# A change to a kernel

A Trainium2 kernel in raw Bass for eight cores. Each change is traced through the code before it is run; then its result is given, and at the end why.

## The inputs

From the reference program:

~~~python
kernel_name = 'mk_recurrent_d1_jaxref_1024_8ab2b6'
def setup_inputs(seed: int = 0):
    np.random.seed(seed)
    _w = jnp.asarray
    def _L0_attn_setup():
        import jax, jax.numpy as jnp
        import numpy as np
        D_MODEL = 1024
        NUM_HEADS = 16
        D_K = D_MODEL // NUM_HEADS
        ROPE_THETA = 10000.0
        def _apply_rope(t):
            S, dk = (t.shape[-2], t.shape[-1])
            inv_freq = 1.0 / ROPE_THETA ** (jnp.arange(0, dk, 2) / dk)
            angles = jnp.outer(jnp.arange(S), inv_freq)
            cos = jnp.repeat(jnp.cos(angles), 2, axis=-1).astype(t.dtype)
            sin = jnp.repeat(jnp.sin(angles), 2, axis=-1).astype(t.dtype)
            t_even = t[..., 0::2]
            t_odd = t[..., 1::2]
            t_rot = jnp.stack([-t_odd, t_even], axis=-1).reshape(t.shape)
            return t * cos + t_rot * sin
        key = jax.random.key(seed)
        kx, kq, kk, kv, ko = jax.random.split(key, 5)
        B, S = (4, 2048)
        std = (2.0 / (D_MODEL + D_MODEL)) ** 0.5
        def w(k):
            return jax.random.truncated_normal(k, -3.0, 3.0, (D_MODEL, D_MODEL), jnp.float32) * std
        return {'x': jax.random.normal(kx, (B, S, D_MODEL), jnp.float32), 'Wq': w(kq), 'Wk': w(kk), 'Wv': w(kv), 'Wo': w(ko)}
    _L0_attn_in = _L0_attn_setup()
    def _L0_ffn_setup():
        import jax, jax.numpy as jnp
        import numpy as np
        B, S, H, F, G = (8, 2048, 1024, 4096, 128)
        EPS = 1e-05
        def _dequant(q, scales, g):
            K, N = q.shape
            w = (q.astype(jnp.float32) - 128.0).reshape(K // g, g, N) * scales[:, None, :]
            return w.reshape(K, N)
        key = jax.random.key(seed)
        ks = jax.random.split(key, 8)
        x = jax.random.normal(ks[0], (B, S, H), dtype=jnp.float32)
        ln_gamma = jnp.ones((H,), jnp.float32)
        ln_beta = jnp.zeros((H,), jnp.float32)
        fc1_q = jax.random.randint(ks[1], (H, F), 0, 256, dtype=jnp.int32)
        fc2_q = jax.random.randint(ks[2], (F, H), 0, 256, dtype=jnp.int32)
        fc1_scales = jax.random.uniform(ks[3], (H // G, F), jnp.float32) * 0.02 + 0.001
        fc2_scales = jax.random.uniform(ks[4], (F // G, H), jnp.float32) * 0.02 + 0.001
        fc1_bias = jax.random.normal(ks[5], (F,), jnp.float32) * 0.02
        fc2_bias = jax.random.normal(ks[6], (H,), jnp.float32) * 0.02
        return {'x': x, 'ln_gamma': ln_gamma, 'ln_beta': ln_beta, 'fc1_q': fc1_q, 'fc1_scales': fc1_scales, 'fc1_bias': fc1_bias, 'fc2_q': fc2_q, 'fc2_scales': fc2_scales, 'fc2_bias': fc2_bias}
    _L0_ffn_in = _L0_ffn_setup()
    _d = {
        "L0_attn_x": _L0_attn_in["x"],
        "L0_attn_Wq": _L0_attn_in["Wq"],
        "L0_attn_Wk": _L0_attn_in["Wk"],
        "L0_attn_Wv": _L0_attn_in["Wv"],
        "L0_attn_Wo": _L0_attn_in["Wo"],
        "L0_ffn_ln_gamma": _L0_ffn_in["ln_gamma"],
        "L0_ffn_ln_beta": _L0_ffn_in["ln_beta"],
        "L0_ffn_fc1_q": _L0_ffn_in["fc1_q"],
        "L0_ffn_fc1_scales": _L0_ffn_in["fc1_scales"],
        "L0_ffn_fc1_bias": _L0_ffn_in["fc1_bias"],
        "L0_ffn_fc2_q": _L0_ffn_in["fc2_q"],
        "L0_ffn_fc2_scales": _L0_ffn_in["fc2_scales"],
        "L0_ffn_fc2_bias": _L0_ffn_in["fc2_bias"],
    }
    _x0 = _d["L0_attn_x"]
    _d["L0_attn_x"] = jax.random.normal(jax.random.fold_in(jax.random.key(seed), 1), (8, 2048, 1024), dtype=_x0.dtype)
    del _x0
    return _d
~~~

## The kernel

This version passes the check below. Parts that the changes do not touch are left out, as marked.

~~~python
import numpy as np
import ml_dtypes
from contextlib import ExitStack
import concourse.bass as bass
import concourse.mybir as mybir
from concourse.bass_utils import run_bass_kernel_spmd
F32 = mybir.dt.float32
BF16 = mybir.dt.bfloat16
I32 = mybir.dt.int32
AF = mybir.ActivationFunctionType
ALU = mybir.AluOpType
AX = mybir.AxisListType
S = 2048
D = 1024
H = 16
DK = 64
F = 4096
NT = S // 128
NCH = D // 128
NFC = F // 128
NP = H // 2
EPS = 1e-5
LN8 = float(np.log(0.125))
BASE = 16896
TOP = 229344
class Eng:
    def __init__(self, sem):
        self.sem = sem
        self.n = 0
        self.items = []
        self.seen = {}
    def do(self, fn):
        self.items.append(fn)
    def tick(self, fn):
        self.n += 1
        self.items.append(lambda e: fn(e).then_inc(self.sem, 1))
        return (self.sem, self.n)
    def wait(self, *toks):
        for tok in toks:
            if tok is None:
                continue
            sem, v = tok
            if self.seen.get(sem.num, 0) >= v:
                continue
            self.seen[sem.num] = v
            self.items.append(lambda e, sem=sem, v=v: e.wait_ge(sem, v))
    def dma(self, slot, out, in_):
        slot.n += 16
        self.items.append(lambda e: e.dma_start(out=out, in_=in_).then_inc(slot.sem, 16))
        return (slot.sem, slot.n)
class Slot:
    def __init__(self, sem):
        self.sem = sem
        self.n = 0
def fap(t, dims, offset=0):
    return bass.AP(t, offset, [[t.shape[1], 128]] + [list(d) for d in dims])
def build_nc():
    nc = bass.Bass("TRN2", target_bir_lowering=False)
    nc.sbuf_base = TOP
    x_d = nc.dram_tensor("x", [S, D], F32, kind="ExternalInput")
    wq_d = nc.dram_tensor("wq", [NP * 128, D], F32, kind="ExternalInput")
    wk_d = nc.dram_tensor("wk", [NP * 128, D], F32, kind="ExternalInput")
    wv_d = nc.dram_tensor("wv", [D, D], F32, kind="ExternalInput")
    wo_d = nc.dram_tensor("wo", [D, D], F32, kind="ExternalInput")
    gam_d = nc.dram_tensor("ln_gamma", [128, NCH], F32, kind="ExternalInput")
    bet_d = nc.dram_tensor("ln_beta", [128, NCH], F32, kind="ExternalInput")
    q1_d = nc.dram_tensor("fc1_q", [NFC * 128, D], I32, kind="ExternalInput")
    s1_d = nc.dram_tensor("fc1_scales", [NFC, D], F32, kind="ExternalInput")
    b1_d = nc.dram_tensor("fc1_bias", [128, NFC], F32, kind="ExternalInput")
    q2_d = nc.dram_tensor("fc2_q", [F, D], I32, kind="ExternalInput")
    s2_d = nc.dram_tensor("fc2_scales", [NFC, D], F32, kind="ExternalInput")
    b2_d = nc.dram_tensor("fc2_bias", [D], F32, kind="ExternalInput")
    ths_d = nc.dram_tensor("ths", [128, S], F32, kind="ExternalInput")
    thc_d = nc.dram_tensor("thc", [128, S], F32, kind="ExternalInput")
    idn_d = nc.dram_tensor("ident", [128, 128], F32, kind="ExternalInput")
    msk_d = nc.dram_tensor("cmask", [128, 128], F32, kind="ExternalInput")
    out_d = nc.dram_tensor("out", [S, D], F32, kind="ExternalOutput")
    y_d = nc.dram_tensor("y_spill", [8 * 128, NFC * 256], BF16, kind="Internal")
    w1_d = nc.dram_tensor("w1_deq", [NFC * 128, D], BF16, kind="Internal")
    w2_d = nc.dram_tensor("w2_deq", [F, D], BF16, kind="Internal")
    l_d = nc.dram_tensor("l_rows", [32 * 4, 512], F32, kind="Internal")
    r_d = nc.dram_tensor("r_rows", [32 * 2, 512], F32, kind="Internal")
    g2_d = nc.dram_tensor("g2_row", [16, 128], F32, kind="Internal")
    def at(name, cols, dt, off):
        return nc.alloc_sbuf_tensor_at(name, [128, cols], dt, offset=off).ap().tensor
    pos = [BASE]
    def const(name, cols, dt, size):
        off = pos[0]
        pos[0] += (cols * size + 31) // 32 * 32
        return at(name, cols, dt, off)
# ... lines 91 to 97 left out
    ones32 = const("ones32", 32, BF16, 2)
# ... lines 99 to 112 left out
    lr = [const(f"lr{i}", 16, F32, 4) for i in range(3)]
    rr = [const(f"rr{i}", 16, F32, 4) for i in range(3)]
    def region(size):
        off = pos[0]
        pos[0] += size
        assert pos[0] <= TOP, pos[0]
        return off
    RA, RB, RC = region(32768), region(32768), region(32768)
    RD = region(16384)
    RE = region(20480)
    RF = region(12288)
    RG = region(18432)
    RH = region(8192)
    RI = region(8192)
    RK = region(20480)
    xn = at("xn", NCH * S, BF16, RA)
    v_tm = at("v_tm", NT * D, BF16, RB)
    o_fm = at("o_fm", NP * S, BF16, RC)
# ... lines 131 to 134 left out
    pbuf = [at(f"pb{i}", 1024, BF16, RF + 2048 * i) for i in range(6)]
    sol = [at(f"sol{i}", 1024, F32, RG + 4096 * i) for i in range(3)]
    rrep = [at(f"rrep{i}", 512, F32, RG + 12288 + 2048 * i) for i in range(3)]
    wqk = [[at(f"wqk{i}{j}", 1024, BF16, RH + 4096 * i + 2048 * j) for j in range(2)] for i in range(2)]
    cos_t = at("cos_t", S, BF16, RI)
    sin_t = at("sin_t", S, BF16, RI + 4096)
# ... lines 141 to 145 left out
    wv = at("wv_sb", NCH * D, BF16, RC)
    ths = at("ths_sb", S, F32, RG)
    thc = at("thc_sb", S, F32, RG + 8192)
# ... lines 149 to 158 left out
    with ExitStack() as es:
        def sem(name):
            return es.enter_context(nc.semaphore(name))
        PE, VE, SC, GP, SP = (Eng(sem(n)) for n in ("cPE", "cVE", "cSC", "cGP", "cSP"))
        def slot(name):
            return Slot(sem(name))
        ps = [es.enter_context(nc.psum_tensor(f"ps{i}", [128, 1024], F32)) for i in range(4)]
        fb = [ps[3][:, 0:512], ps[3][:, 512:1024]]
# ... lines 167 to 169 left out
        sl_wv = [slot(f"sWV{i}") for i in range(NCH)]
        sl_w = [slot(f"sW{i}") for i in range(2)]
        sl_sw = [slot(f"sSW{i}") for i in range(2)]
        sl_l = [slot(f"sL{i}") for i in range(3)]
        sl_lr = [slot(f"sLR{i}") for i in range(3)]
        sl_r = [slot(f"sR{i}") for i in range(3)]
        sl_rb = [slot(f"sRB{i}") for i in range(3)]
# ... lines 177 to 186 left out
        now = [0]
        put_off = []
        def later(n, fn):
            put_off.append((now[0] + n, fn))
        def step():
            now[0] += 1
            due = [p for p in put_off if p[0] <= now[0]]
            for p in due:
                put_off.remove(p)
            for p in due:
                p[1]()
        t_c = None
# ... lines 199 to 201 left out
        GP.do(lambda e: e.memset(ones32[:], 1.0))
# ... lines 203 to 205 left out
        t_eps = GP.tick(lambda e: e.memset(eps[:], EPS))
        GP.wait(t_eps)
        GP.do(lambda e: e.memset(hsel[0:64, 0:1], 1.0))
        t_gp0 = GP.tick(lambda e: e.memset(hsel[64:128, 1:2], 1.0))
        def load_wqk(m, wait=None):
            GP.wait(wait)
            GP.dma(sl_w[m % 2], wqk[m % 2][0][:], wq_d[128 * m:128 * (m + 1), :])
            return GP.dma(sl_w[m % 2], wqk[m % 2][1][:], wk_d[128 * m:128 * (m + 1), :])
        t_wqk = {0: load_wqk(0)}
        t_x = {0: (sl_x[0].sem, 16)}
        t_xn, t_T, t_ev, t_ag, t_r1 = {}, {}, {}, {}, {}
        def load_x(t):
            if t >= 4:
                SP.wait(t_xn[t - 4])
            t_x[t] = SP.dma(sl_x[t % 4], xbuf[t % 4][:], x_d[128 * t:128 * (t + 1), :])
# ... lines 221 to 233 left out
        def norm(t):
            xb, xo = xbuf[t % 4], xnb[t % 2]
            VE.wait(t_r1[t], t_T.get(t - 2))
            t_xn[t] = VE.tick(lambda e: e.tensor_scalar(
                xo[:], xb[:], mv[:, 2 * t:2 * t + 1], r1[:, t:t + 1], ALU.subtract, ALU.mult))
        def transp(t):
            xo = xnb[t % 2]
            pt = fb[t % 2].bitcast(BF16)
            PE.wait(t_xn[t], t_idn, t_ev.get(t - 2))
            for fc in range(NCH):
                fn = (lambda fc: lambda e: e.transpose(
                    pt[:, 128 * fc:128 * (fc + 1)], xo[:, 128 * fc:128 * (fc + 1)], idn[:]))(fc)
                if fc < NCH - 1:
                    PE.do(fn)
                else:
                    t_T[t] = PE.tick(fn)
            SC.wait(t_T[t])
            t_ev[t] = SC.tick(lambda e: e.activation(
                fap(xn, [[S, NCH], [1, 128]], offset=128 * t),
                pt.rearrange("p (a b) -> p a b", b=128), AF.Copy))
        f_free = {0: None, 1: None}
        f_next = [0]
        t_raw, t_sq, t_nq, t_swap, t_rope = {}, {}, {}, {}, {}
# ... lines 257 to 259 left out
        t_nm, t_neg, t_row, t_stb, t_trn = {}, {}, {}, {}, {}
        def take_bank():
            b = f_next[0] % 2
            f_next[0] += 1
            PE.wait(f_free[b])
            return b
        def unit(m, j, tg, bank=None, free=None):
            state = {}
            def one(fc):
                if fc == 0:
                    if bank is None:
                        state["b"] = take_bank()
                        state["p"] = fb[state["b"]]
                    else:
                        PE.wait(free)
                        state["p"] = bank
                    PE.wait(t_wqk[m], t_ev[4 * tg + 3])
                p = state["p"]
                w = wqk[m % 2][j]
                fn = (lambda e: e.matmul(p, w[:, 128 * fc:128 * (fc + 1)],
                                         xn[:, S * fc + 512 * tg:S * fc + 512 * (tg + 1)],
                                         start=(fc == 0), stop=(fc == NCH - 1)))
                if fc < NCH - 1:
                    PE.do(fn)
                    return
                tok = PE.tick(fn)
                t_unit[(m, j, tg)] = tok
                VE.wait(tok, t_rope.get((m - 1, j)))
                t_raw[(m, j, tg)] = VE.tick(lambda e: e.tensor_copy(raw[j][:, 512 * tg:512 * (tg + 1)], p))
                if bank is None:
                    f_free[state["b"]] = t_raw[(m, j, tg)]
                if tg == 3:
                    swap(m, j)
                    square(m, j)
                    later(2, lambda: rope(m, j))
                    if j == 1 and m + 2 < NP:
                        t_wqk[m + 2] = load_wqk(m + 2, tok)
            return [(1.0, (lambda fc: lambda: one(fc))(fc)) for fc in range(NCH)]
        def swap(m, j):
            SP.wait(t_raw[(m, j, 3)], t_rope.get((m - 1, j)))
            for a, b in ((0, 32), (32, 0), (64, 96), (96, 64)):
                t_swap[(m, j)] = SP.dma(sl_sw[j], swp[j][a:a + 32, :], raw[j][b:b + 32, :])
        def square(m, j):
            VE.wait(t_raw[(m, j, 3)], t_sqf[0])
            t_sq[(m, j)] = VE.tick(lambda e: e.tensor_mul(sq[:], raw[j][:], raw[j][:]))
        def norm_mm(m, j):
            b = take_bank()
            PE.wait(t_sq[(m, j)], t_gp0)
            for tg in range(4):
                fn = (lambda tg: lambda e: e.matmul(
                    ps[3][32 * tg:32 * (tg + 1), 512 * b:512 * (b + 1)], hsel[:],
                    sq[:, 512 * tg:512 * (tg + 1)], start=True, stop=True,
                    tile_position=(0, 32 * tg), skip_group_check=True))(tg)
                if tg < 3:
                    PE.do(fn)
                else:
                    tok = PE.tick(fn)
            t_sqf[0] = tok
            VE.wait(tok)
            if j == 0:
                VE.wait(t_trn.get(m - 1))
            t_nm[(m, j)] = VE.tick(lambda e: e.reduce_max(nm[:, j:j + 1], fb[b], axis=AX.X))
            f_free[b] = t_nm[(m, j)]
        def bound_rows(m):
            b = take_bank()
            PE.wait(t_nm[(m, 0)], t_nm[(m, 1)], t_c)
            PE.do(lambda e: e.transpose(ps[3][0:1, 512 * b:512 * b + 128], nm[:, 0:1], idn_f[:]))
            tok = PE.tick(lambda e: e.transpose(ps[3][0:1, 512 * b + 128:512 * b + 256], nm[:, 1:2], idn_f[:]))
            t_trn[m] = tok
            VE.wait(tok)
            tok = VE.tick(lambda e: e.reduce_max(
                nm2[0:1, 0:2], ps[3][0:1, 512 * b:512 * b + 256].rearrange("p (a b) -> p a b", b=128), axis=AX.X))
            f_free[b] = tok
            VE.wait(tok)
            tok = VE.tick(lambda e: e.tensor_scalar(
                nm2[0:1, 2:3], nm2[0:1, 0:1], nm2[0:1, 1:2], 1e-18, ALU.mult, ALU.max))
            SC.wait(tok, t_gp0)
            tok = SC.tick(lambda e: e.activation(nm2[0:1, 3:4], nm2[0:1, 2:3], AF.Ln))
            SC.wait(tok)
            tok = SC.tick(lambda e: e.activation(nm2[0:1, 2:3], nm2[0:1, 3:4], AF.Exp, scale=0.5,
                                                 bias=ln8[0:1, 0:1]))
            VE.wait(tok)
            t_stb[m] = VE.tick(lambda e: e.tensor_scalar(
                stb[0:1, 0:1], nm2[0:1, 2:3], 1.0, -1.0, ALU.add, ALU.mult))
        def bound_bc(m):
            b = take_bank()
            PE.wait(t_stb[m])
            tok = PE.tick(lambda e: e.matmul(fb[b][:, 0:1], ones_row[0:1, :], stb[0:1, 0:1], start=True, stop=True))
            VE.wait(tok)
            t_neg[m] = VE.tick(lambda e: e.tensor_copy(negub[:, m:m + 1], fb[b][:, 0:1]))
            f_free[b] = t_neg[m]
        def rope(m, j):
            VE.wait(t_swap[(m, j)], t_cos)
            VE.do(lambda e: e.tensor_mul(swp[j][:], swp[j][:], sin_t[:]))
            tok = VE.tick(lambda e: e.tensor_mul(raw[j][:], raw[j][:], cos_t[:]))
            def add():
                VE.wait(tok, t_last_s.get(m - 2))
                t_rope[(m, j)] = VE.tick(lambda e: e.tensor_add(qb[m % 2][j][:], raw[j][:], swp[j][:]))
            if now[0] >= NT + 1 + 20 * (m - 1):
                add()
            else:
                later(NT + 1 + 20 * (m - 1) - now[0], add)
# ... lines 362 to 365 left out
        t_cos = None
        stats(0)
        for t in range(NT):
# ... lines 369 to 374 left out
            if t == 5:
                GP.wait(t_x[4])
                t_wv = [GP.dma(sl_wv[fc], wv[:, 1024 * fc:1024 * (fc + 1)], wv_d[128 * fc:128 * (fc + 1), :])
                        for fc in range(NCH)]
                t_wqk[1] = load_wqk(1)
# ... lines 380 to 384 left out
            if t % 4 == 3:
                tg = t // 4
                for j in range(2):
                    if tg == 0 and j == 0:
                        u_free = {0: None, 1: None}
                    for _, fn in unit(0, j, tg, bank=ps[2][:, 512 * j:512 * (j + 1)], free=u_free[j]):
                        fn()
                    u_free[j] = t_raw[(0, j, tg)]
        for b in range(2):
            f_free[b] = t_ev[NT - 2 + b]
        SC.wait(t_th)
        SC.do(lambda e: e.activation(cos_t[:], thc[:], AF.Sin))
        t_cos = SC.tick(lambda e: e.activation(sin_t[:], ths[:], AF.Sin))
        def g2_chain():
            VE.wait(t_c, t_r1[NT - 1])
            tok = VE.tick(lambda e: e.tensor_mul(g2t[:], r1[:], r1[:]))
            VE.wait(tok)
            tok = VE.tick(lambda e: e.tensor_mul(g2t[:], g2t[:], fap(mv, [[2, NT]], offset=1)))
            SC.wait(tok)
            tok = SC.tick(lambda e: e.activation(lnv[:], g2t[:], AF.Ln, bias=eps[:, 0:1]))
            SC.wait(tok)
            tok = SC.tick(lambda e: e.activation(g2t[:], lnv[:], AF.Exp, scale=-0.5))
            later(1, lambda: g2_row(tok))
            VE.do(lambda e: e.tensor_scalar_mul(b2h[:], b2h[:], 0.5))
        def g2_row(tok):
            b = take_bank()
            PE.wait(tok, t_c)
            tok = PE.tick(lambda e: e.transpose(ps[3][0:16, 512 * b:512 * b + 128], g2t[:, 0:16], idn_f[:]))
            VE.wait(tok)
            tok = VE.tick(lambda e: e.tensor_copy(g2b[0:16, :], ps[3][0:16, 512 * b:512 * b + 128]))
            f_free[b] = tok
            SP.wait(tok)
            t_row[0] = SP.dma(sl_g, g2_d[:], g2b[0:16, :])
        t_v = {}
        def v_tile(t):
            z = ps[t % 2]
            PE.wait(t_v.get(t - 2))
            for hf in range(2):
                for fc in range(NCH):
                    PE.wait(t_wv[fc])
                    fn = (lambda hf, fc: lambda e: e.matmul(
                        z[:, 512 * hf:512 * (hf + 1)], xn[:, S * fc + 128 * t:S * fc + 128 * (t + 1)],
                        wv[:, 1024 * fc + 512 * hf:1024 * fc + 512 * (hf + 1)],
                        start=(fc == 0), stop=(fc == NCH - 1)))(hf, fc)
                    if (hf, fc) == (1, NCH - 1):
                        tok = PE.tick(fn)
                    else:
                        PE.do(fn)
            VE.wait(tok)
            t_v[t] = VE.tick(lambda e: e.tensor_copy(v_tm[:, 1024 * t:1024 * (t + 1)], z[:]))
        for t in range(NT):
            step()
            v_tile(t)
            if t == 2:
                norm_mm(0, 0)
            if t == 3:
                norm_mm(0, 1)
            if t == 5:
                bound_rows(0)
            if t == 7:
                bound_bc(0)
            if t == 9:
                g2_chain()
        fill = []
        extra = {}
        for m in range(1, NP):
            end = 64 * m
            extra[end - 26] = (1.0, (lambda m: lambda: norm_mm(m, 0))(m))
            extra[end + 6] = (1.0, (lambda m: lambda: norm_mm(m, 1))(m))
            extra[end + 12] = (0.2, (lambda m: lambda: bound_rows(m))(m))
            extra[end + 20] = (0.1, (lambda m: lambda: bound_bc(m))(m))
            for j in range(2):
                for tg in range(4):
                    for k, item in enumerate(unit(m, j, tg)):
                        fill.append(item)
        units, fill = fill, []
        for k in range(max(extra) + 1):
            if k in extra:
                fill.append(extra[k])
            fill.append(units[k] if k < len(units) else (1.0, lambda: None))
        filled = [0.0]
        def fill_to(target):
            while fill and filled[0] + 0.5 * fill[0][0] <= target:
                cost, fn = fill.pop(0)
                filled[0] += cost
                fn()
        total = sum(c for c, _ in fill)
        lead = 33.0
        fill_to(lead)
# ... lines 474 to 476 left out
        def dq_load(k):
            w, c = jobs[k]
            qd, sd = ((q1_d, s1_d), (q2_d, s2_d))[w]
            if k < 2:
                SP.wait(*t_free0)
            else:
                SP.wait(t_dv[k - 2])
            SP.dma(sl_dl[k % 2], dqi[k % 2][:], qd[128 * c:128 * (c + 1), :])
            t_dl[k] = SP.dma(sl_dl[k % 2], dqs[k % 2][:], bass.AP(sd, c * D, [[0, 128], [1, D]]))
        def dq_do(k):
            w, c = jobs[k]
            VE.wait(t_dl[k], t_ds.get(k - 2))
            if k < 2:
                VE.wait(*t_free0)
            t_dv[k] = VE.tick(lambda e: e.scalar_tensor_tensor(
                dqo[k % 2][:], dqi[k % 2][:], -128.0, dqs[k % 2][:], ALU.add, ALU.mult))
            SP.wait(t_dv[k])
            t_ds[k] = SP.dma(sl_ds[k % 2], (w1_d, w2_d)[w][128 * c:128 * (c + 1), :], dqo[k % 2][:])
        t_s, t_p, t_pfree = {}, {}, {}
        t_bank = [None]
        t_sol_free = {}
        t_o = {}
        slot_of = {}
        used = [0]
        t_exp_bank = {0: None, 1: None}
        def scores(m, qg, kt):
# ... lines 503 to 508 left out
            if m == 0:
                PE.wait(t_v[NT - 2], t_v[NT - 1])
# ... lines 511 to 524 left out
            p = pbuf[u]
            SC.wait(tok, t_neg[m], t_pfree.get(u))
            tok = SC.tick(lambda e: e.activation(
                fap(p, [[512, 2], [1, n]], offset=off), fap(z, [[512, 2], [1, n]], offset=off),
                AF.Exp, bias=negub[:, m:m + 1], scale=0.125))
            t_exp_bank[half] = tok
            if kt >= 4 * qg:
                GP.wait(tok, t_msk)
                if kt == 1 and qg == 0:
                    GP.do(lambda e: e.memset(fap(p, [[512, 2], [1, 128]]), 0.0))
# ... lines 535 to 538 left out
        def values(m, qg, c):
            K = 4 * qg + 4
            for kt in (2 * c, 2 * c + 1):
                off = max(0, 128 * (kt - 4 * qg))
                p = pbuf[slot_of[(m, qg, kt)]]
                PE.wait(t_p[(m, qg, kt)])
                if kt == 0:
                    PE.wait(t_bank[0])
                for jj in range(2):
                    h = 2 * m + jj
                    PE.do((lambda jj, h, kt, p, off: lambda e: e.matmul(
                        ps[2][64 * jj:64 * (jj + 1), off:512],
                        v_tm[:, 1024 * kt + 64 * h:1024 * kt + 64 * (h + 1)],
                        p[:, 512 * jj + off:512 * (jj + 1)], start=(kt == 0), stop=(kt == K - 1),
                        tile_position=(0, 64 * jj), skip_group_check=True))(jj, h, kt, p, off))
            for jj in range(2):
                for kt in (2 * c, 2 * c + 1):
                    off = max(0, 128 * (kt - 4 * qg))
                    if qg == 0 and kt == 1:
                        off = 0
                    p = pbuf[slot_of[(m, qg, kt)]]
                    row = 32 * (2 * jj + kt % 2)
                    fn = (lambda jj, kt, p, off, row: lambda e: e.matmul(
                        ps[2][row:row + 32, 512 + off:1024], ones32[:],
                        p[:, 512 * jj + off:512 * (jj + 1)], start=(kt < 2), stop=(kt >= K - 2),
                        tile_position=(0, row), skip_group_check=True))(jj, kt, p, off, row)
                    if (jj, kt) == (1, 2 * c + 1):
                        tok = PE.tick(fn)
                    else:
                        PE.do(fn)
            for kt in (2 * c, 2 * c + 1):
                t_pfree[slot_of[(m, qg, kt)]] = tok
            if 2 * c + 2 == K:
                group_end(m, qg, tok)
        def group_end(m, qg, tok):
            g = 4 * m + qg
            i = g % 3
            VE.wait(tok, t_sol_free.get(i))
            t_ev_o = VE.tick(lambda e: e.tensor_copy(sol[i][:], ps[2][:]))
            t_bank[0] = t_ev_o
            SP.wait(t_ev_o)
            t_l = SP.dma(sl_l[i], l_d[4 * g:4 * g + 4, :],
                         bass.AP(sol[i], 512, [[32 * 1024, 4], [1, 512]]))
            def a():
                SP.wait(t_l)
                t_lr = SP.dma(sl_lr[i], fap(lr[i], [[4, 4], [1, 4]]),
                              bass.AP(l_d, 4 * g * 512, [[4, 128], [512, 4], [1, 4]]))
                later(2, lambda: b(t_lr))
            def b(t_lr):
                VE.wait(t_lr)
                tok = VE.tick(lambda e: e.tensor_add(
                    fap(rr[i], [[4, 2], [1, 4]]), fap(lr[i], [[8, 2], [1, 4]]), fap(lr[i], [[8, 2], [1, 4]], offset=4)))
                VE.wait(tok)
                tok = VE.tick(lambda e: e.reciprocal(rr[i][:, 8:16], rr[i][:, 0:8]))
                SP.wait(tok)
                t_r = SP.dma(sl_r[i], bass.AP(r_d, 2 * g * 512, [[4, 128], [512, 2], [1, 4]]),
                             fap(rr[i], [[4, 2], [1, 4]], offset=8))
                later(1, lambda: c(t_r))
            def c(t_r):
                SP.wait(t_r)
                for jj in range(2):
                    t_rb = SP.dma(sl_rb[i], rrep[i][64 * jj:64 * (jj + 1), :],
                                  bass.AP(r_d, (2 * g + jj) * 512, [[0, 64], [1, 512]]))
                later(2, lambda: d(t_rb))
            def d(t_rb):
                GP.wait(t_rb, t_ev_o)
                t_o[g] = GP.tick(lambda e: e.tensor_mul(
                    o_fm[:, S * m + 512 * qg:S * m + 512 * (qg + 1)], sol[i][:, 0:512], rrep[i][:]))
                t_sol_free[i] = t_o[g]
            later(1, a)
        kinds = []
        for m in range(NP):
            for qg in range(4):
                for c in range(2 * qg + 2):
                    kinds.append((m, qg, c, 2.1 if c == 2 * qg + 1 else 3.2 if c == 2 * qg else 3.6))
# ... lines 614 to 617 left out
        def load_g2():
            GP.wait(t_row[0], t_rope[(NP - 1, 1)])
            t_g2[0] = GP.dma(sl_gr, g2_rep[:], bass.AP(g2_d, 0, [[0, 128], [1, S]]))
        def make_h(fc):
            VE.wait(t_g2[0], t_c, t_unit[(NP - 1, 1, 3)])
            tok = VE.tick(lambda e: e.tensor_mul(xn[:, S * fc:S * (fc + 1)], xn[:, S * fc:S * (fc + 1)], g2_rep[:]))
            VE.wait(tok)
            t_h[fc] = VE.tick(lambda e: e.tensor_scalar(
                xn[:, S * fc:S * (fc + 1)], xn[:, S * fc:S * (fc + 1)], gam[:, fc:fc + 1], bet[:, fc:fc + 1],
                ALU.mult, ALU.add))
        t_w1, t_c1 = {}, {}
        def load_w1(f):
            if f < 4:
                SP.wait(t_unit[(NP - 1, 1, 3)])
            else:
                SP.wait(t_c1[f - 4])
            if f < 2:
                SP.wait(t_ds[NFC - 1], t_ds[NFC - 2])
            t_w1[f] = SP.dma(sl_w1[f % 4], w1t[f % 4][:], w1_d[128 * f:128 * (f + 1), :])
# ... lines 637 to 642 left out
        for s, (m, qg, c, w) in enumerate(kinds):
# ... lines 644 to 660 left out
            if s == ns - 20:
# ... lines 662 to 674 left out
        t_ring = {}
        n_ring = 0
        t_w2 = None
        t_wo = None
# ... lines 679 to 717 left out
        t_s_free, t_z_free, t_o_out, t_fin, t_xt, t_sd = {}, {}, {}, {}, {}, {}
        def load_y(g):
            i = g % 3
            if g == 0:
                SP.wait(t_dv[len(jobs) - 1], t_ds[len(jobs) - 1], t_ds[len(jobs) - 2])
            elif g < 3:
                SP.wait(t_c1[NFC - 1])
            else:
                SP.wait(t_z[2 * (g - 3) + 1])
            SP.wait(t_ys[NFC - 1], t_ys[NFC - 2])
            t_y[g] = SP.dma(sl_y[i], ybuf[i][:], y_d[128 * g:128 * (g + 1), :])
        def load_xt(t):
            SP.wait(t_fin.get(t - 2), t_h[NCH - 1])
            t_xt[t] = SP.dma(sl_xt[t % 2], xt[t % 2][:], x_d[128 * t:128 * (t + 1), :])
        def out_proj(t):
            z = ps[2 - 2 * (t % 2)]
            PE.wait(t_wo, t_o[31], t_s_free.get(t - 2), t_bank[0], t_ring[2], t_ring[3], t_ring[0], t_ring[1])
            for hf in range(2):
                for fc in range(NCH):
                    fn = (lambda hf, fc: lambda e: e.matmul(
                        z[:, 512 * hf:512 * (hf + 1)], o_fm[:, S * fc + 128 * t:S * fc + 128 * (t + 1)],
                        wo[:, 1024 * fc + 512 * hf:1024 * fc + 512 * (hf + 1)],
                        start=(fc == 0), stop=(fc == NCH - 1)))(hf, fc)
                    if (hf, fc) == (1, NCH - 1):
                        t_sd[t] = PE.tick(fn)
                    else:
                        PE.do(fn)
# ... lines 745 to 807 left out
_CONST_CACHE = {}
def _constants():
# ... lines 810 to 814 left out
    def wrap(a):
        a = (a + np.pi) % (2 * np.pi) - np.pi
        return np.clip(a, -3.1415925, 3.1415925).astype(np.float32)
    s = wrap(ang)
    _CONST_CACHE.update(
        ths=np.concatenate([-s, s, -s, s], axis=0),
        thc=np.tile(wrap(ang + np.pi / 2), (4, 1)),
# ... lines 822 to 831 left out
    def pairs(w):
        w = np.asarray(w, np.float32)[:, c["wperm"]].reshape(NCH, 128, NP, 128)
        return np.ascontiguousarray(w.transpose(2, 1, 0, 3).reshape(NP * 128, D))
# ... lines 835 to 856 left out
~~~

## The check

Each version is built for the chip and then run in the instruction-level simulator with its race detector on. The run must end, and the outputs must be finite and agree with the reference within bounds. A version can fail by a data race, a semaphore race, a deadlock, NaN or inf, wrong values, a read of memory that it has not written, or a refusal by the build. The simulator fills memory that was never written with NaN and refuses most reads of bytes that still belong to an earlier tile.

## Change 1, to the kernel above

~~~diff
--- before.py
+++ after.py
@@ -78,8 +78,6 @@
     y_d = nc.dram_tensor("y_spill", [8 * 128, NFC * 256], BF16, kind="Internal")
     w1_d = nc.dram_tensor("w1_deq", [NFC * 128, D], BF16, kind="Internal")
     w2_d = nc.dram_tensor("w2_deq", [F, D], BF16, kind="Internal")
-    l_d = nc.dram_tensor("l_rows", [32 * 4, 512], F32, kind="Internal")
-    r_d = nc.dram_tensor("r_rows", [32 * 2, 512], F32, kind="Internal")
     g2_d = nc.dram_tensor("g2_row", [16, 128], F32, kind="Internal")
     def at(name, cols, dt, off):
         return nc.alloc_sbuf_tensor_at(name, [128, cols], dt, offset=off).ap().tensor
@@ -95,7 +93,7 @@
     idn = const("idn", 128, BF16, 2)
     idn_f = const("idn_f", 128, F32, 4)
     msk = const("msk", 128, BF16, 2)
-    ones32 = const("ones32", 32, BF16, 2)
+    ones64 = const("ones64", 64, BF16, 2)
     hsel = const("hsel", 32, BF16, 2)
     ones_row = const("ones_row", 128, BF16, 2)
     mv = const("mv", 2 * NT, F32, 4)
@@ -110,8 +108,6 @@
     nm2 = const("nm2", 4, F32, 4)
     stb = const("stb", 2, BF16, 2)
     negub = const("negub", NP, F32, 4)
-    lr = [const(f"lr{i}", 16, F32, 4) for i in range(3)]
-    rr = [const(f"rr{i}", 16, F32, 4) for i in range(3)]
     def region(size):
         off = pos[0]
         pos[0] += size
@@ -133,8 +129,8 @@
     swp = [at(f"swp{j}", S, BF16, RE + 8192 + 4096 * j) for j in range(2)]
     sq = at("sq", S, BF16, RE + 16384)
     pbuf = [at(f"pb{i}", 1024, BF16, RF + 2048 * i) for i in range(6)]
-    sol = [at(f"sol{i}", 1024, F32, RG + 4096 * i) for i in range(3)]
-    rrep = [at(f"rrep{i}", 512, F32, RG + 12288 + 2048 * i) for i in range(3)]
+    sol = [at(f"sol{i}", 512, F32, RG + 2048 * i) for i in range(2)]
+    linv = [at(f"linv{i}", 512, F32, RG + 4096 + 2048 * i) for i in range(2)]
     wqk = [[at(f"wqk{i}{j}", 1024, BF16, RH + 4096 * i + 2048 * j) for j in range(2)] for i in range(2)]
     cos_t = at("cos_t", S, BF16, RI)
     sin_t = at("sin_t", S, BF16, RI + 4096)
@@ -143,7 +139,7 @@
     dqo = [at(f"dqo{i}", 1024, BF16, RK + 16384 + 2048 * i) for i in range(2)]
     xbuf = [at(f"xbuf{i}", D, F32, RK + 4096 * i) for i in range(4)]
     xnb = [at(f"xnb{i}", D, BF16, RK + 16384 + 2048 * i) for i in range(2)]
-    wv = at("wv_sb", NCH * D, BF16, RC)
+    wv = [at(f"wv{p}", NCH * 256, BF16, RC + 4096 * (4 + p)) for p in range(4)]
     ths = at("ths_sb", S, F32, RG)
     thc = at("thc_sb", S, F32, RG + 8192)
     g2_rep = at("g2_rep", S, BF16, RI)
@@ -167,13 +163,9 @@
         sl_c, sl_cp, sl_cm = slot("sC"), slot("sCP"), slot("sCM")
         sl_x = [slot(f"sX{i}") for i in range(4)]
         sl_th = slot("sTH")
-        sl_wv = [slot(f"sWV{i}") for i in range(NCH)]
+        sl_wv = [slot(f"sWV{i}") for i in range(4)]
         sl_w = [slot(f"sW{i}") for i in range(2)]
         sl_sw = [slot(f"sSW{i}") for i in range(2)]
-        sl_l = [slot(f"sL{i}") for i in range(3)]
-        sl_lr = [slot(f"sLR{i}") for i in range(3)]
-        sl_r = [slot(f"sR{i}") for i in range(3)]
-        sl_rb = [slot(f"sRB{i}") for i in range(3)]
         sl_dl = [slot(f"sDL{i}") for i in range(2)]
         sl_ds = [slot(f"sDS{i}") for i in range(2)]
         sl_g, sl_gr = slot("sG"), slot("sGR")
@@ -199,7 +191,7 @@
         SP.dma(sl_x[0], xbuf[0][:], x_d[0:128, :])
         t_idn = GP.dma(sl_cp, idn[:], idn_d[:])
         t_msk = GP.dma(sl_cm, msk[:], msk_d[:])
-        GP.do(lambda e: e.memset(ones32[:], 1.0))
+        GP.do(lambda e: e.memset(ones64[:], 1.0))
         GP.do(lambda e: e.memset(ones_row[:], 1.0))
         GP.do(lambda e: e.memset(hsel[:], 0.0))
         GP.do(lambda e: e.memset(ln8[:], LN8))
@@ -257,6 +249,7 @@
         t_sqf = [None]
         t_last_s = {}
         t_unit = {}
+        t_wv, t_v, t_vmm = {}, {}, {}
         t_nm, t_neg, t_row, t_stb, t_trn = {}, {}, {}, {}, {}
         def take_bank():
             b = f_next[0] % 2
@@ -291,10 +284,41 @@
                 if tg == 3:
                     swap(m, j)
                     square(m, j)
-                    later(2, lambda: rope(m, j))
+                    later(3, lambda: rope(m, j))
                     if j == 1 and m + 2 < NP:
                         t_wqk[m + 2] = load_wqk(m + 2, tok)
             return [(1.0, (lambda fc: lambda: one(fc))(fc)) for fc in range(NCH)]
+        def load_wv(p):
+            t_wv[p] = GP.dma(sl_wv[p], fap(wv[p], [[256, NCH], [1, 256]]),
+                             bass.AP(wv_d, 256 * p, [[D, 128], [128 * D, NCH], [1, 256]]))
+        def v_unit(p, t2, bank=None, free=None):
+            state = {}
+            def one(u, fc):
+                t = 2 * t2 + u
+                if (u, fc) == (0, 0):
+                    if bank is None:
+                        state["b"] = take_bank()
+                        state["p"] = fb[state["b"]]
+                    else:
+                        PE.wait(free)
+                        state["p"] = bank
+                    PE.wait(t_wv[p], t_ev[2 * t2 + 1])
+                z = state["p"]
+                fn = (lambda e: e.matmul(
+                    z[:, 256 * u:256 * (u + 1)], xn[:, S * fc + 128 * t:S * fc + 128 * (t + 1)],
+                    wv[p][:, 256 * fc:256 * (fc + 1)], start=(fc == 0), stop=(fc == NCH - 1)))
+                if (u, fc) != (1, NCH - 1):
+                    PE.do(fn)
+                    return
+                tok = PE.tick(fn)
+                t_vmm[p] = tok
+                VE.wait(tok)
+                t_v[(p, t2)] = VE.tick(lambda e: e.tensor_copy(
+                    fap(v_tm, [[D, 2], [1, 256]], offset=2 * D * t2 + 256 * p),
+                    z.rearrange("p (a b) -> p a b", b=256)))
+                if bank is None:
+                    f_free[state["b"]] = t_v[(p, t2)]
+            return [(0.5, (lambda u, fc: lambda: one(u, fc))(u, fc)) for u in range(2) for fc in range(NCH)]
         def swap(m, j):
             SP.wait(t_raw[(m, j, 3)], t_rope.get((m - 1, j)))
             for a, b in ((0, 32), (32, 0), (64, 96), (96, 64)):
@@ -355,10 +379,10 @@
             def add():
                 VE.wait(tok, t_last_s.get(m - 2))
                 t_rope[(m, j)] = VE.tick(lambda e: e.tensor_add(qb[m % 2][j][:], raw[j][:], swp[j][:]))
-            if now[0] >= NT + 1 + 20 * (m - 1):
+            if now[0] >= 4 + 20 * (m - 1):
                 add()
             else:
-                later(NT + 1 + 20 * (m - 1) - now[0], add)
+                later(4 + 20 * (m - 1) - now[0], add)
         for t in range(1, 4):
             load_x(t)
         load_c = [(idn_f, idn_d[:]), (gam, gam_d[:]), (bet, bet_d[:]), (b1, b1_d[:]),
@@ -372,11 +396,9 @@
             if t + 4 < NT:
                 load_x(t + 4)
             transp(t)
-            if t == 5:
-                GP.wait(t_x[4])
-                t_wv = [GP.dma(sl_wv[fc], wv[:, 1024 * fc:1024 * (fc + 1)], wv_d[128 * fc:128 * (fc + 1), :])
-                        for fc in range(NCH)]
-                t_wqk[1] = load_wqk(1)
+            if t == 2:
+                GP.wait(t_x[3])
+                load_wv(0)
             if t == 11:
                 for dst, src in load_c:
                     t_c = SP.dma(sl_c, dst[:], src)
@@ -384,14 +406,19 @@
                 t_th = SP.dma(sl_th, ths[:], ths_d[:])
             if t % 4 == 3:
                 tg = t // 4
-                for j in range(2):
-                    if tg == 0 and j == 0:
-                        u_free = {0: None, 1: None}
-                    for _, fn in unit(0, j, tg, bank=ps[2][:, 512 * j:512 * (j + 1)], free=u_free[j]):
+                def first_qk(j):
+                    for _, fn in unit(0, j, tg, bank=ps[2][:, 512 * j:512 * (j + 1)], free=t_raw.get((0, j, tg - 1))):
                         fn()
-                    u_free[j] = t_raw[(0, j, tg)]
-        for b in range(2):
-            f_free[b] = t_ev[NT - 2 + b]
+                first_qk(0)
+                for k in range(2):
+                    t2 = 2 * tg + k
+                    for _, fn in v_unit(0, t2, bank=ps[k][:, 0:512], free=t_v.get((0, t2 - 2))):
+                        fn()
+                if tg == 3:
+                    for b in range(2):
+                        f_free[b] = t_ev[NT - 2 + b]
+                    norm_mm(0, 0)
+                first_qk(1)
         SC.wait(t_th)
         SC.do(lambda e: e.activation(cos_t[:], thc[:], AF.Sin))
         t_cos = SC.tick(lambda e: e.activation(sin_t[:], ths[:], AF.Sin))
@@ -415,53 +442,40 @@
             f_free[b] = tok
             SP.wait(tok)
             t_row[0] = SP.dma(sl_g, g2_d[:], g2b[0:16, :])
-        t_v = {}
-        def v_tile(t):
-            z = ps[t % 2]
-            PE.wait(t_v.get(t - 2))
-            for hf in range(2):
-                for fc in range(NCH):
-                    PE.wait(t_wv[fc])
-                    fn = (lambda hf, fc: lambda e: e.matmul(
-                        z[:, 512 * hf:512 * (hf + 1)], xn[:, S * fc + 128 * t:S * fc + 128 * (t + 1)],
-                        wv[:, 1024 * fc + 512 * hf:1024 * fc + 512 * (hf + 1)],
-                        start=(fc == 0), stop=(fc == NCH - 1)))(hf, fc)
-                    if (hf, fc) == (1, NCH - 1):
-                        tok = PE.tick(fn)
-                    else:
-                        PE.do(fn)
-            VE.wait(tok)
-            t_v[t] = VE.tick(lambda e: e.tensor_copy(v_tm[:, 1024 * t:1024 * (t + 1)], z[:]))
-        for t in range(NT):
-            step()
-            v_tile(t)
-            if t == 2:
-                norm_mm(0, 0)
-            if t == 3:
-                norm_mm(0, 1)
-            if t == 5:
-                bound_rows(0)
-            if t == 7:
-                bound_bc(0)
-            if t == 9:
-                g2_chain()
+        GP.wait(t_x[NT - 1])
+        t_wqk[1] = load_wqk(1)
+        for p in range(1, 4):
+            load_wv(p)
+        order = [("q", 1), ("q", 2), ("v", 1), ("q", 3), ("q", 4), ("v", 2), ("q", 5), ("q", 6), ("v", 3), ("q", 7)]
+        extra = [(4.0, (1.0, lambda: norm_mm(0, 1))),
+                 (9.0, (0.2, lambda: bound_rows(0))), (17.0, (0.1, lambda: bound_bc(0)))]
+        units = []
+        at_pos = 0.0
+        for what, m in order:
+            if what == "q":
+                extra.append((at_pos + 38, (1.0, (lambda m: lambda: norm_mm(m, 0))(m))))
+                extra.append((at_pos + 70, (1.0, (lambda m: lambda: norm_mm(m, 1))(m))))
+                extra.append((at_pos + 76, (0.2, (lambda m: lambda: bound_rows(m))(m))))
+                extra.append((at_pos + 84, (0.1, (lambda m: lambda: bound_bc(m))(m))))
+                for j in range(2):
+                    for tg in range(4):
+                        units += unit(m, j, tg)
+            else:
+                for t2 in range(8):
+                    units += v_unit(m, t2)
+            at_pos += 64
         fill = []
-        extra = {}
-        for m in range(1, NP):
-            end = 64 * m
-            extra[end - 26] = (1.0, (lambda m: lambda: norm_mm(m, 0))(m))
-            extra[end + 6] = (1.0, (lambda m: lambda: norm_mm(m, 1))(m))
-            extra[end + 12] = (0.2, (lambda m: lambda: bound_rows(m))(m))
-            extra[end + 20] = (0.1, (lambda m: lambda: bound_bc(m))(m))
-            for j in range(2):
-                for tg in range(4):
-                    for k, item in enumerate(unit(m, j, tg)):
-                        fill.append(item)
-        units, fill = fill, []
-        for k in range(max(extra) + 1):
-            if k in extra:
-                fill.append(extra[k])
-            fill.append(units[k] if k < len(units) else (1.0, lambda: None))
+        at_pos = 0.0
+        while units or extra:
+            if extra and (extra[0][0] <= at_pos or not units):
+                if extra[0][0] > at_pos:
+                    fill.append((1.0, lambda: None))
+                    at_pos += 1.0
+                else:
+                    fill.append(extra.pop(0)[1])
+            else:
+                fill.append(units.pop(0))
+                at_pos += fill[-1][0]
         filled = [0.0]
         def fill_to(target):
             while fill and filled[0] + 0.5 * fill[0][0] <= target:
@@ -470,6 +484,9 @@
                 fn()
         total = sum(c for c, _ in fill)
         lead = 33.0
+        fill_to(12.0)
+        for _ in range(3):
+            step()
         fill_to(lead)
         jobs = [(0, c) for c in range(NFC)] + [(1, c) for c in range(NFC)]
         t_dl, t_dv, t_ds = {}, {}, {}
@@ -493,8 +510,7 @@
             SP.wait(t_dv[k])
             t_ds[k] = SP.dma(sl_ds[k % 2], (w1_d, w2_d)[w][128 * c:128 * (c + 1), :], dqo[k % 2][:])
         t_s, t_p, t_pfree = {}, {}, {}
-        t_bank = [None]
-        t_sol_free = {}
+        t_bank = [None, None]
         t_o = {}
         slot_of = {}
         used = [0]
@@ -506,8 +522,8 @@
             z = ps[half]
             qa, ka = qb[m % 2]
             PE.wait(t_rope[(m, 0)], t_rope[(m, 1)], t_exp_bank[half])
-            if m == 0:
-                PE.wait(t_v[NT - 2], t_v[NT - 1])
+            if m == 0 and kt < 2:
+                PE.wait(t_v[(0, 6)], t_v[(0, 7)])
             for jj in range(2):
                 r = 64 * jj
                 fn = (lambda jj, r: lambda e: e.matmul(
@@ -530,87 +546,55 @@
             t_exp_bank[half] = tok
             if kt >= 4 * qg:
                 GP.wait(tok, t_msk)
-                if kt == 1 and qg == 0:
-                    GP.do(lambda e: e.memset(fap(p, [[512, 2], [1, 128]]), 0.0))
                 tok = GP.tick(lambda e: e.tensor_mul(
                     fap(p, [[512, 2], [1, 128]], offset=off), fap(p, [[512, 2], [1, 128]], offset=off),
                     fap(msk, [[0, 2], [1, 128]])))
             t_p[(m, qg, kt)] = tok
         def values(m, qg, c):
             K = 4 * qg + 4
-            for kt in (2 * c, 2 * c + 1):
-                off = max(0, 128 * (kt - 4 * qg))
-                p = pbuf[slot_of[(m, qg, kt)]]
-                PE.wait(t_p[(m, qg, kt)])
-                if kt == 0:
-                    PE.wait(t_bank[0])
-                for jj in range(2):
-                    h = 2 * m + jj
-                    PE.do((lambda jj, h, kt, p, off: lambda e: e.matmul(
-                        ps[2][64 * jj:64 * (jj + 1), off:512],
-                        v_tm[:, 1024 * kt + 64 * h:1024 * kt + 64 * (h + 1)],
-                        p[:, 512 * jj + off:512 * (jj + 1)], start=(kt == 0), stop=(kt == K - 1),
-                        tile_position=(0, 64 * jj), skip_group_check=True))(jj, h, kt, p, off))
-            for jj in range(2):
+            PE.wait(t_v[(m // 2, c)])
+            for what in range(2):
                 for kt in (2 * c, 2 * c + 1):
                     off = max(0, 128 * (kt - 4 * qg))
-                    if qg == 0 and kt == 1:
-                        off = 0
                     p = pbuf[slot_of[(m, qg, kt)]]
-                    row = 32 * (2 * jj + kt % 2)
-                    fn = (lambda jj, kt, p, off, row: lambda e: e.matmul(
-                        ps[2][row:row + 32, 512 + off:1024], ones32[:],
-                        p[:, 512 * jj + off:512 * (jj + 1)], start=(kt < 2), stop=(kt >= K - 2),
-                        tile_position=(0, row), skip_group_check=True))(jj, kt, p, off, row)
-                    if (jj, kt) == (1, 2 * c + 1):
-                        tok = PE.tick(fn)
-                    else:
-                        PE.do(fn)
+                    PE.wait(t_p[(m, qg, kt)])
+                    if kt == 0:
+                        PE.wait(t_bank[what])
+                    for jj in range(2):
+                        at_v = 1024 * kt + 64 * (2 * m + jj)
+                        w = v_tm[:, at_v:at_v + 64] if what == 0 else ones64[:]
+                        fn = (lambda what, jj, kt, p, off, w: lambda e: e.matmul(
+                            ps[2][64 * jj:64 * (jj + 1), 512 * what + off:512 * (what + 1)], w,
+                            p[:, 512 * jj + off:512 * (jj + 1)], start=(kt == 0), stop=(kt == K - 1),
+                            tile_position=(0, 64 * jj), skip_group_check=True))(what, jj, kt, p, off, w)
+                        if (what, kt, jj) == (1, 2 * c + 1, 1):
+                            tok = PE.tick(fn)
+                        else:
+                            PE.do(fn)
             for kt in (2 * c, 2 * c + 1):
                 t_pfree[slot_of[(m, qg, kt)]] = tok
             if 2 * c + 2 == K:
                 group_end(m, qg, tok)
         def group_end(m, qg, tok):
             g = 4 * m + qg
-            i = g % 3
-            VE.wait(tok, t_sol_free.get(i))
-            t_ev_o = VE.tick(lambda e: e.tensor_copy(sol[i][:], ps[2][:]))
-            t_bank[0] = t_ev_o
-            SP.wait(t_ev_o)
-            t_l = SP.dma(sl_l[i], l_d[4 * g:4 * g + 4, :],
-                         bass.AP(sol[i], 512, [[32 * 1024, 4], [1, 512]]))
-            def a():
-                SP.wait(t_l)
-                t_lr = SP.dma(sl_lr[i], fap(lr[i], [[4, 4], [1, 4]]),
-                              bass.AP(l_d, 4 * g * 512, [[4, 128], [512, 4], [1, 4]]))
-                later(2, lambda: b(t_lr))
-            def b(t_lr):
-                VE.wait(t_lr)
-                tok = VE.tick(lambda e: e.tensor_add(
-                    fap(rr[i], [[4, 2], [1, 4]]), fap(lr[i], [[8, 2], [1, 4]]), fap(lr[i], [[8, 2], [1, 4]], offset=4)))
-                VE.wait(tok)
-                tok = VE.tick(lambda e: e.reciprocal(rr[i][:, 8:16], rr[i][:, 0:8]))
-                SP.wait(tok)
-                t_r = SP.dma(sl_r[i], bass.AP(r_d, 2 * g * 512, [[4, 128], [512, 2], [1, 4]]),
-                             fap(rr[i], [[4, 2], [1, 4]], offset=8))
-                later(1, lambda: c(t_r))
-            def c(t_r):
-                SP.wait(t_r)
-                for jj in range(2):
-                    t_rb = SP.dma(sl_rb[i], rrep[i][64 * jj:64 * (jj + 1), :],
-                                  bass.AP(r_d, (2 * g + jj) * 512, [[0, 64], [1, 512]]))
-                later(2, lambda: d(t_rb))
-            def d(t_rb):
-                GP.wait(t_rb, t_ev_o)
-                t_o[g] = GP.tick(lambda e: e.tensor_mul(
-                    o_fm[:, S * m + 512 * qg:S * m + 512 * (qg + 1)], sol[i][:, 0:512], rrep[i][:]))
-                t_sol_free[i] = t_o[g]
-            later(1, a)
+            i = g % 2
+            SC.wait(tok, t_o.get(g - 2))
+            t_bank[1] = SC.tick(lambda e: e.activation(linv[i][:], ps[2][:, 512:1024], AF.Ln))
+            SC.wait(t_bank[1])
+            t_li = SC.tick(lambda e: e.activation(linv[i][:], linv[i][:], AF.Exp, scale=-1.0))
+            VE.wait(tok, t_o.get(g - 2))
+            t_bank[0] = VE.tick(lambda e: e.tensor_copy(sol[i][:], ps[2][:, 0:512]))
+            GP.wait(t_li, t_bank[0])
+            if m >= 4:
+                GP.wait(t_vmm[m - 4])
+            t_o[g] = GP.tick(lambda e: e.tensor_mul(
+                o_fm[:, S * m + 512 * qg:S * m + 512 * (qg + 1)], sol[i][:], linv[i][:]))
         kinds = []
         for m in range(NP):
             for qg in range(4):
                 for c in range(2 * qg + 2):
-                    kinds.append((m, qg, c, 2.1 if c == 2 * qg + 1 else 3.2 if c == 2 * qg else 3.6))
+                    w = 1.8 if c == 2 * qg + 1 else 3.0 if c == 2 * qg else 3.2
+                    kinds.append((m, qg, c, w + (2.0 if c == 0 else 4.0 if c == 1 else 0.0)))
         last_fill = 20 * (NP - 1) - 7
         weight = sum(k[3] for k in kinds[:last_fill])
         t_h = {}
@@ -658,6 +642,8 @@
                 if done + 2 < len(jobs):
                     dq_load(done + 2)
                 done += 1
+            if s == 6:
+                g2_chain()
             if s == ns - 20:
                 load_g2()
             if ns - 18 <= s < ns - 2 and (s - ns + 18) % 2 == 0:
@@ -731,7 +717,7 @@
             t_xt[t] = SP.dma(sl_xt[t % 2], xt[t % 2][:], x_d[128 * t:128 * (t + 1), :])
         def out_proj(t):
             z = ps[2 - 2 * (t % 2)]
-            PE.wait(t_wo, t_o[31], t_s_free.get(t - 2), t_bank[0], t_ring[2], t_ring[3], t_ring[0], t_ring[1])
+            PE.wait(t_wo, t_o[31], t_s_free.get(t - 2), t_bank[0], t_bank[1], t_ring[2], t_ring[3], t_ring[0], t_ring[1])
             for hf in range(2):
                 for fc in range(NCH):
                     fn = (lambda hf, fc: lambda e: e.matmul(
~~~

### Trace

1. Hunks, in order.
 - `l_d`, `r_d`, `lr`, `rr` and slots `sl_l`, `sl_lr`, `sl_r`, `sl_rb` go. `ones32` becomes `ones64`.
 - `sol` and `linv` become two buffers each of 512 F32 in RG.
 - `wv` becomes four [128, 2048] BF16 tiles at RC+16384..32768, with four `sl_wv`.
 - `rope` is put off by 3 steps instead of 2. The `add` threshold goes from `NT + 1` to 4.
 - `load_wv` and `v_unit` are new. `v_tile` and its 16 steps go.
 - First q/k units, v units and `norm_mm(0, 0)` now sit in the t loop.
 - The fill list is rebuilt from `order` and sorted `extra`. `fill_to(12.0)`, three `step()` calls, then `fill_to(lead)`.
 - `values` puts sums on all 64 rows per head. `group_end` uses Ln and Exp on ScalarE, a copy on VectorE, a product on GpSimd.
 - `g2_chain` moves to s == 6. `out_proj` also waits on `t_bank[1]`.

2. Space. `ones64` adds 64 bytes; six removed 64-byte tiles give back 384. RG holds 4096 + 4096 = 8192 of 18432 bytes. `wv[3]` ends at RC+32768. Nothing grows past the old total.

3. Does `load_wv` fill what `v_unit` reads? Tile side [128, 8, 256]; DRAM side row `128*fc + partition`, column `256p..256p+255`. One DMA per slot, so the wait value is 16. The F32 to BF16 cast is issued from GpSimd, which the Trainium skill's DMA page requires for casts. `wv[p][:, 256*fc:...]` matches.

4. Two groups share one bank in `v_unit`: u=0 on columns 0..255, then u=1 on 256..511. The second start clears bits over the whole bank, not data (the Trainium skill's PSUM page). Group u=0 has had its eighth matmul by then, so its sums stay.

5. `o_fm` for m=4 lies on `wv[0]` (RC+16384). `GP.wait(t_vmm[m - 4])` covers the reads, provided the token is from t2=7. For m=7 it is `t_vmm[3]`; `values(6, 3, 7)` already needed `t_v[(3, 7)]`, so that unit is fully issued. Closed.

6. `values`/`group_end`: `t_bank[0]` (VectorE, columns 0..511) and `t_bank[1]` (ScalarE, columns 512..1023) are different banks. At kt == 0 each is waited on for its own `what`. For kt=1, qg=0, columns 0..127 are skipped, and kt=0 had already written all 512, so the removed memset leaves no hole. `linv[i]` reuse waits on `t_o.get(g - 2)`, and the in-place Exp waits on `t_bank[1]`. These hold.

7. Now the put-off rope of pair 0. At t=15, `first_qk(0)` finishes `unit(0, 0, 3)`. It calls `swap(0, 0)`, `square(0, 0)` and `later(3, lambda: rope(m, j))`. Three further steps are needed. The printed ones are `for _ in range(3): step()`, and they stand after `fill_to(12.0)`. What does `fill_to(12.0)` issue?

8. Fill by hand. `order[0]` is ("q", 1), so the first eight unit items are `unit(1, 0, 0)`, cost 1.0 each. Items fc=0..3 bring `filled` to 4.0; the extra at 4.0, `norm_mm(0, 1)`, makes 5.0; fc=4..7 make 9.0. One item of `unit(1, 0, 1)` makes 10.0, `bound_rows(0)` 10.2, two more 11.2 and 12.2. The next is refused. So `unit(1, 0, 0)` is complete before the first of the three steps.

9. Its last item runs `VE.wait(tok, t_rope.get((m - 1, j)))` with m=1, j=0. `t_rope[(0, 0)]` is set only by `add()` inside `rope(0, 0)`, not yet called, so `.get` gives None and `Eng.wait` skips it. Then VectorE copies pair 1's queries into `raw[0][:, 0:512]`, where pair 0's queries still stand.

10. Who still reads the old bytes? `swap(0, 0)` has four SP DMAs with source `raw[0][b:b + 32, :]`, all 2048 columns. Their completion token `t_swap[(0, 0)]` is waited on by VectorE only in `rope(0, 0)`. The overwriting copy waits on the PE token of `unit(1, 0, 0)`. Could that carry an order? PE waited there on `t_wqk[1]`, `t_ev[3]`, a bank release and, through `norm_mm`, on `t_sq`. None of these follows the SP swap: `square` waits on `t_raw` and `t_sqf`; `load_wqk(1)` waits on `t_x[15]`, an earlier SP load on its own semaphore. Here neither VectorE nor PE has waited on the swap DMAs' semaphore, nor on anything behind it. The DMA read and the VectorE write of `raw[0]` are therefore unordered.

11. In the version before, rope(0, 0) was issued at the second v step, long before any `unit(1, ...)`, so `.get((0, 0))` returned a real token, whose chain included `t_swap`. The removed v loop took that order with it.

12. The consequence even with the DMA early: `rope(0, 0)` at the third step multiplies `raw[0]` by `cos_t`, and columns 0..511 are pair 1's by VectorE issue order. `qb[0][0]` for query rows 0..511 of heads 0 and 1 is finite but wrong. `square(0, 0)` precedes the overwrite on VectorE, so the bound is still from pair 0.

13. Buffer `raw[1]`: `unit(1, 1, 0)` starts at unit position 32; `fill_to(lead)` with 33.0 comes after the three steps, so `t_rope[(0, 1)]` exists when it is needed. Only j=0 is hit. `rope(0, j)` runs after `t_cos` is set.

14. Bank rotation. Extras at 4, 9, 17, 38, 70, 76, 84 each fall in a different unit of 8, so two banks suffice for them. `g2_row` also takes a bank, one step after s == 6. If it fell inside the unit at 64..72, which holds `norm_mm(1, 1)` at 70, that unit's open bank would be handed out again. The fill target per s is in lines left out, so this stays a possibility only.

15. Weighing. Build rules and waits show no cycle: every token waited on has an earlier producer. The unordered pair of step 10 exists on every schedule, and with the race detector on it should be met as the run reaches the copy, before outputs are compared. If the detector needed real overlap, the same overwrite would surface as wrong values. Forecast: a data race on `raw[0]` between the swap DMAs of pair 0 and VectorE's copy for pair 1, with wrong values as second choice.

Verdict before the run: it fails with a data race (chance of passing: 4 in 100).

### Result

The version failed with a data race.

~~~text
RaceCondition: Single-core race (core 0)
WRITE(raw0_72) without proper synchronization with prior op READ(raw0_72) that updates sSW0 to 16, but this WRITE only waited on sSW0 >= 0. The prior op is SDMA packets on HWDGE queue of SP (qSPDynamicHW) engines 0,1,2,3,4,5,6,7,8,9,10,11,12,13,14,15 (#23 on engine 0).
Prior Instruction I-166 :  SP DMACopy out=[dt.bfloat16@swp0_74_set:[[2048, 32], [1, 2048]]] in=[dt.bfloat16@raw0_72_set+65536:[[2048, 32], [1, 2048]]] queue=qSPDynamicHW mode=Copy oob_is_err=True cce_op=AluOpType.bypass single_packet=False ant_dge_precooked=False  update:S[sSW0]+=16
Current Instruction I-2224 : DVE TensorCopy out=[dt.bfloat16@raw0_72_set:[[2048, 128], [1, 512]]] in=[dt.float32@ps3_set+512:[[1024, 128], [1, 512]]]  update:S[cVE]++1
~~~

## Trying a fix

Steps 7 to 10 found this. I-166 is a `swap(0, 0)` DMA, counted by `sSW0`; I-2224 is the columns 0..511 copy of `unit(1, 0, 0)`. Stopping the early fill at 6.0 puts `rope(0, 0)` first. `held` guards against step 14's possible repeated bank.

~~~diff
--- before.py
+++ after.py
@@ -246,4 +246,5 @@
         f_free = {0: None, 1: None}
         f_next = [0]
+        held = [None]
         t_raw, t_sq, t_nq, t_swap, t_rope = {}, {}, {}, {}, {}
         t_sqf = [None]
@@ -253,4 +254,6 @@
         t_nm, t_neg, t_row, t_stb, t_trn = {}, {}, {}, {}, {}
         def take_bank():
+            if f_next[0] % 2 == held[0]:
+                f_next[0] += 1
             b = f_next[0] % 2
             f_next[0] += 1
@@ -263,4 +266,5 @@
                     if bank is None:
                         state["b"] = take_bank()
+                        held[0] = state["b"]
                         state["p"] = fb[state["b"]]
                     else:
@@ -282,4 +286,5 @@
                 if bank is None:
                     f_free[state["b"]] = t_raw[(m, j, tg)]
+                    held[0] = None
                 if tg == 3:
                     swap(m, j)
@@ -299,4 +304,5 @@
                     if bank is None:
                         state["b"] = take_bank()
+                        held[0] = state["b"]
                         state["p"] = fb[state["b"]]
                     else:
@@ -319,4 +325,5 @@
                 if bank is None:
                     f_free[state["b"]] = t_v[(p, t2)]
+                    held[0] = None
             return [(0.5, (lambda u, fc: lambda: one(u, fc))(u, fc)) for u in range(2) for fc in range(NCH)]
         def swap(m, j):
@@ -485,5 +492,5 @@
         total = sum(c for c, _ in fill)
         lead = 33.0
-        fill_to(12.0)
+        fill_to(6.0)
         for _ in range(3):
             step()
~~~

At 6.0 the fill holds five matmuls of `unit(1, 0, 0)` and `norm_mm(0, 1)`. Three steps then issue both ropes of pair 0, so the later copy finds a real `t_rope[(0, 0)]`, behind `t_swap`. The fill after `lead` is the same, and no space is added. `held` only diverts an extra from an open unit's bank. Left-out lines may hide another race, such as one over `ps[2]` or the moved `g2_chain`; a pass is more likely than not. Chance of passing: 72 in 100.

The patched version passed the check.

The run confirms that stopping the fill at 6.0 cures the reported race; the patched version was not run on a chip. The rest of `unit(1, 0, 0)` and `bound_rows(0)` now follow both ropes of pair 0, so some early fill is given up. `held` guards a clash that rests on left-out pacing lines, and no run tested it alone. `t_rope.get((m - 1, j))` can still skip silently, in `swap` too.

## Why change 1 failed

The rule behind the message: a VectorE write to bytes that an earlier SP DMA reads must be ordered after that DMA's completion, by its own wait or through a chain of other waits. The Trainium skill's DMA page likewise names the completion semaphore as the ordering available. Before the change, `rope(0, 0)` was issued ahead of every unit of pair 1, so the same lookup returned a token with `t_swap` behind it.

A chip would be harmed (not run). Whatever the DMA timing, VectorE overwrites queries of pair 0 before `rope(0, 0)` multiplies `raw[0]` by `cos_t`.

The trace in hindsight. The trace's forecast was right. Steps 8 to 10 decided it, and they hold on a recount, as do the byte sums and the `raw[1]` position of 32. Step 14 rested on left-out pacing lines, as it said. The failing run does not settle its `g2_row` doubt, and the pass of the patched version does not either, since `held` rules that clash out whether or not it would have come up. The failing run confirms the pair of step 10; it did not reach the wrong values of step 12.

To carry over. When a build-time schedule is reordered and waits come from `dict.get`, replay the issue order to check that each token is recorded before it is looked up. A missing entry drops the wait without an error and can free a buffer that a DMA and a put-off instruction still read.
